# A change to a kernel

A Trainium2 kernel in raw Bass. Each change is traced through the code before it is run; then its result is given, and at the end why.

## The inputs

From the reference program:

~~~python
kernel_name = 'mk_rec_standalone_d1_rec_r8_0d7084'
~~~

The reference program's inputs, by name, type and shape:

~~~text
r_conts: float32 [2048, 13]
r_cates: int32 [2048, 26]
L0_rec_combs: float32 [2048, 741]
L0_rec_emb_table: float32 [12500, 64]
L0_rec_W1: float32 [3237, 1024]
L0_rec_b1: float32 [1024]
L0_rec_ln1_g: float32 [1024]
L0_rec_ln1_b: float32 [1024]
L0_rec_W2: float32 [1024, 1024]
L0_rec_b2: float32 [1024]
L0_rec_ln2_g: float32 [1024]
L0_rec_ln2_b: float32 [1024]
L0_rec_Wout: float32 [1024, 1]
L0_rec_bout: float32 [1]
~~~

## The kernel

This version passes the check below. Parts that the changes do not touch are left out, as marked.

~~~python
from contextlib import ExitStack
import numpy as np
import concourse.bass as bass
from concourse import mybir
F32 = mybir.dt.float32
F32R = mybir.dt.float32r
I32 = mybir.dt.int32
U32 = mybir.dt.uint32
ALU = mybir.AluOpType
ACT = mybir.ActivationFunctionType
P = 128
BATCH = 2048
TILES = BATCH // P
CONT = 13
CATE = 26
FIELDS = CONT + CATE
DIM = 64
VOCAB = 12500
HID = 1024
HALF = HID // 2
EPS = 1e-5
PAIR_ROW0 = FIELDS * DIM
EK = CATE * DIM // P
CC = CONT * CATE
NN = CONT * (CONT - 1) // 2
CONT_AT = CC + NN
FT = 3
PART = CONT_AT + CONT + 1 - FT * P
PART_PAD = 59
PACKED = FT * P + PART_PAD
V_AT = CONT_AT - FT * P
CATE_PAIRS = CATE * (CATE - 1) // 2
NF = 6
FK = 1
KT = EK + NF
# ... lines 36 to 38 left out
Y_PART = 2
Y_PARTS = K2 // Y_PART
GROUPS = ((0, 4), (4, 7), (7, 10), (10, 13))
NG = len(GROUPS)
SAMPLES = 4
QUAD = 32
E_ROWS = QUAD - CATE
E_LOW = CONT - E_ROWS
E_COLS = CONT + E_LOW
E_SLOTS = E_COLS // SAMPLES
MOVE = CATE + E_SLOTS
WIDE = MOVE * SAMPLES
STEPS = P // SAMPLES // 2
FILLS = 4
PER_FILL = STEPS // FILLS
V_TILES = (CONT + 1) // 2
V_FIRST = (V_TILES - 1, 0, 1, 2)
V_BEHIND = {9: 3, 10: 4, 11: 5}
TABLE_BEHIND = 6
V_LAST = 5
IN_FLIGHT = 4
COPIES = 4
COPY_ROWS = VOCAB // COPIES
COPY_RUN = 25
STEADY = (0, "own 1", 1, 2, 3, "factor prev", 4, "own 2", "late prev", 13, 14, "own 3", 15, 16, 17, 18, 5,
          "gram 0", 6, "gram 1", 7, "gram 2", 8, "gram 3", 9, 10, "next 0", 11, 12)
FIRST = (0, 1, 2, 3, "own 1", 4, 5, 6, "v 3", "own 2", "v 4", 7, 8, "v 5", "own 3", 9, 10, "gram 0", "gram 1", 11,
         "gram 2", "gram 3", "next 0", 12)
SECOND = (0, 1, 2, 3, "factor prev", "own 1", 13, 14, 4, "late prev", 15, 5, 6, "own 2", 16, 17, 18, 7, "own 3", 8, 9,
          "gram 0", "gram 1", 10, "gram 2", "gram 3", 11, "next 0", 12)
LAST = (0, "own 1", 1, 2, 3, "factor prev", 4, "own 2", "late prev", 13, 14, 15, "own 3", 16, 17, 18, 5,
        "gram 0", 6, "gram 1", 7, "gram 2", 8, "gram 3", 9, 10, 11, "factor", 12)
EMB_WAIT = {a: g + 1 for g, (a, b) in enumerate(GROUPS)}
def cont_at(i):
    return i * (FIELDS - 1) - i * (i - 1) // 2
def cate_at(f):
    return f * (CATE - 1) - f * (f - 1) // 2
def nn_at(i):
    return i * (CONT - 1) - i * (i - 1) // 2
def feature_tiles():
    cate0 = PAIR_ROW0 + CONT_AT
    return [(s, PAIR_ROW0 + P * s) for s in range(FT)] + [(FT + 1, cate0), (FT + 2, cate0 + P)]
def mixed_tile():
    left = CATE_PAIRS - 2 * P
    even, row = left // 16 * 16, PAIR_ROW0 + CONT_AT + 2 * P
    return [(0, CONT_AT - FT * P, PAIR_ROW0 + FT * P), (PART_PAD, even, row),
            (PART_PAD + even, left - even, row + even), (PART, PART_PAD - PART, PAIR_ROW0)]
def feature_rows():
    return np.arange(VOCAB, VOCAB + P, dtype=np.int32).reshape(P, FK)
def build(nc, conts, cates, emb, W1, b1, g1, be1, W2, b2, g2, be2, Wout, bout, rows, out):
    table = nc.dram_tensor("table_scratch", (VOCAB + P, DIM), F32, kind="Internal").ap()
    h1_dram = nc.dram_tensor("h1_scratch", (P, TILES, HID), F32, kind="Internal").ap()
    with ExitStack() as memory:
        def sb(name, shape, dt=F32, ctx=memory):
            return ctx.enter_context(nc.sbuf_tensor(name, shape, dt))
        def sem(name):
            return memory.enter_context(nc.semaphore(name))
        raw = ExitStack()
        raw_hi = [sb(f"raw_hi{k}", [P, HID], F32, raw) for k in range(KT)]
        raw_lo = [sb(f"raw_lo{k}", [P, HID], F32, raw) for k in range(KT)]
        spare = sb("spare", [P, 2 * STEPS * P], F32, raw)
# ... lines 100 to 107 left out
        x_hl = sb("x_hl", [P, 2, EK, P], F32R)
        xb = sb("xb", [P, CATE * DIM])
        dots = sb("dots", [P, CATE, QUAD])
        chosen = dots[:, :, :].rearrange("p g b -> p (g b)")[:, 0:CATE_PAIRS]
        parts = dots[:, EK:CATE, :].rearrange("p g b -> p (g b)")
        vbd = parts[:, 0:V_TILES * CONT].rearrange("p (n i) -> p n i", i=CONT)
        e_cols = parts[:, 128:128 + E_COLS]
        e_low = parts[:, 160:160 + 4 * SAMPLES]
        feats = sb("feats", [P, PACKED])
        h1_row = sb("h1_row", [P, HID])
        pairs = h1_row[:, 0:CATE * QUAD].rearrange("p (g b) -> p g b", b=QUAD)
        conts_sb = sb("conts_sb", [P, TILES * CONT])
        c1 = sb("c1", [P, CONT])
        idx_all = sb("idx_all", [P, TILES * CATE], U32)
        idx = idx_all[:, 0:2 * CATE].rearrange("p (x f) -> p x f", x=2)
        rows_sb = sb("rows_sb", [P, FK], I32)
        limit = sb("limit", [P, FK])
        last_row = sb("last_row", [P, DIM])
        ee_bc = sb("ee_bc", [P, NN])
        ident = sb("ident", [P, P])
        small = sb("small", [P, 4 * 4])
        bn = small[:, 0:12].rearrange("p (h s) -> p h s", h=2)
        mv = small[:, 12:14]
        bout_bc = small[:, 14:15]
        st = sb("st", [P, 8])
        logit, prob = conts_sb[:, 0:TILES], conts_sb[:, TILES:2 * TILES]
        g1_col = sb("g1_col", [P, K2])
        be1_col = sb("be1_col", [P, K2])
        spare_at = [0]
        def lent(n):
            spare_at[0] += n
            return spare[:, spare_at[0] - n:spare_at[0]]
        cates_sb = lent(TILES * CATE).bitcast(I32)
        cates_f = lent(TILES * CATE)
        shift = lent(TILES * CATE)
        eT = lent(CONT)
        ee = lent(NN)[0:DIM, :]
        ones = lent(P)[0:DIM, :]
        e13 = lent(2 * DIM)[0:CONT, :].rearrange("p (a d) -> p a d", a=2)
        y_hi = w1_hi[:, 0:2, :].rearrange("p a (k b) -> p a k b", k=K2)
        y_lo = w1_lo[:, 0:2, :].rearrange("p a (k b) -> p a k b", k=K2)
        h1 = raw_hi[2:4]
        y = raw_lo[2][:, :].rearrange("p (k b) -> p k b", k=K2)
        h2 = raw_lo[3][:, :]
        w2_hi, w2_lo = w1_hi[:, W2_AT:W2_AT + K2, :], w1_lo[:, W2_AT:W2_AT + K2, :]
        n2 = raw_lo[12:14]
        a2 = raw_lo[14:16]
        r2 = raw_lo[16][:, :]
        b2_bc, g2_bc, be2_bc, wout_bc = [raw_hi[k][:, :] for k in range(12, 16)]
        def pb(name):
            return memory.enter_context(nc.psum_tensor(name, [P, 2, HALF], F32))
        acc = [pb("acc0"), pb("acc1")]
        tr = pb("tr")
        gr = pb("gr")
        cates_in = sem("cates_in")
        conts_in = sem("conts_in")
        e13_in = sem("e13_in")
        rows_in = sem("rows_in")
        last_row_in = sem("last_row_in")
        filled = sem("filled")
        table_in = [sem(f"table_in{n}") for n in range(COPIES)]
        last_rows_in = sem("last_rows_in")
        idx_step = sem("idx_step")
        idx_done = sem("idx_done")
        ident_ready = sem("ident_ready")
        w1_in = [sem(f"w1_in{k}") for k in range(KT)]
        v_rows_in = [sem(f"v_rows_in{n}") for n in range(V_TILES)]
        b1_in = sem("b1_in")
        v_in = sem("v_in")
        w1_rounded = sem("w1_rounded")
        w1_split = sem("w1_split")
        v_done = sem("v_done")
        eT_ready = sem("eT_ready")
        setup = sem("setup")
        vbd_ready = sem("vbd_ready")
        s_ready = sem("s_ready")
        setup_done = sem("setup_done")
        gathered = [sem(f"gathered{g}") for g in range(NG)]
        trans_ready = sem("trans_ready")
        ts_hi = sem("ts_hi")
        ts_lo = sem("ts_lo")
        conts_done = sem("conts_done")
        cc_turned = sem("cc_turned")
        cc_whole = sem("cc_whole")
        feat_done = sem("feat_done")
# ... lines 193 to 232 left out
        prob_done = sem("prob_done")
        out_done = sem("out_done")
        passed = sem("passed")
        LN_STEPS = 8
        def at(x):
            return slice(x, x + 1) if isinstance(x, int) else bass.ds(x, 1)
        block = memory.enter_context(nc.Block())
        def stands_alone(eng):
            eng.sem_inc(passed, 1)
        def t_bank(g):
            return (tr[:, 0, :], gr[:, 1, :])[g % 2]
        def gram_part(q, s):
            banks = (gr, tr)[q % 2][QUAD * s:QUAD * (s + 1), :, 0:PER_FILL * WIDE]
            return banks.rearrange("p u (c g s) -> p s u c g", c=PER_FILL, s=SAMPLES)[:, s, :, :, 0:CATE]
        def cc_part(q, half):
            at = slice(half * P // 2, (half + 1) * P // 2)
            banks = (gr, tr)[q % 2][at, :, 0:PER_FILL * WIDE].rearrange("p u (c w) -> p u c w", c=PER_FILL)
            to = cc_dots[at, :, :].rearrange("p e (u j) -> p u j e", u=2)
            return to[:, :, PER_FILL * q:PER_FILL * (q + 1), :], banks[:, :, :, SAMPLES * CATE:WIDE]
        def dots_part(q, s):
            to = dots[QUAD * s:QUAD * (s + 1), :, :].rearrange("p g (u j) -> p u j g", u=2)
            return to[:, :, PER_FILL * q:PER_FILL * (q + 1), :]
        def still_to(h, a, b, of):
            return g_still[DIM * h:DIM * (h + 1), :, of + 2 * a:2 * b:2].rearrange("p (j s) f -> p s j f", s=SAMPLES)
        def still_from(a, b, of):
            return x_hl[DIM * of:DIM * (of + 1), 0, a:b, :].rearrange("p k (s j) -> p s j k", s=SAMPLES)
        def still_psum(g, of):
            a, b = GROUPS[g]
            bank = t_bank(g)[DIM * of:DIM * (of + 1), 0:(b - a) * P]
            return bank.rearrange("p (k s j) -> p s j k", k=b - a, s=SAMPLES)
        def move_part(n, of, to):
            a, b = GROUPS[n]
            return (g_move[DIM * to:DIM * (to + 1), of + 2 * a:2 * b:2, :],
                    x_hl[DIM * of:DIM * (of + 1), 0, a:b, :])
        def late_view(h):
            return f_slots[:, h, FT:NF, :].rearrange("p k b -> p (k b)")
        def late_psum():
            return gr[:, 0, 0:3 * P]
        def factor_view(h):
            return f_slots[:, h, 0:FT, :].rearrange("p k b -> p (k b)")
        def factor_psum():
            return tr[:, 1, 0:FT * P]
        def tail_view(h):
            return f_slots[0:PART_PAD, h, FT, :]
        def tail_psum():
            return gr[0:PART_PAD, 0, 3 * P:4 * P]
        def sums2(par):
            return acc[par]
        def load_h1(eng, x, par):
            if not isinstance(x, int) or x >= 2:
                eng.wait_ge(t2_ready, x - 1)
                stands_alone(eng)
            eng.dma_start(h1[par][:, :], h1_dram[:, at(x), :].rearrange("p o n -> p (o n)")).then_inc(h1_in[par], 16)
        def v_rows(n):
            m = min(P, CONT * DIM - n * P)
            return raw_hi[EK + n][0:m, :] if n < NF else h1_row[0:m, :]
        @block.sync
        def _(sp):
            sp.dma_start(e13[:, 0, :], emb[0:CONT, :]).then_inc(e13_in, 16)
            sp.dma_start(last_row[:, :], emb[VOCAB - 1:VOCAB, :].to_broadcast([P, DIM])).then_inc(last_row_in, 16)
            sp.dma_start(e13[:, 1, :], emb[0:CONT, :]).then_inc(e13_in, 16)
            def v_load(n):
                return v_rows(n), W1[n * P:n * P + v_rows(n).shape[0], :], v_rows_in[n]
            def table_copy(n):
                part = slice(n * COPY_ROWS, (n + 1) * COPY_ROWS)
                runs = [t[part, :].rearrange("(a r) d -> a (r d)", r=COPY_RUN) for t in (table, emb)]
                return runs[0], runs[1], table_in[n]
            loads = [v_load(n) for n in V_FIRST]
            for k in range(EK):
                row = (CONT + 2 * k) * DIM
                loads.append((raw_lo[k][:, :], W1[row:row + P, :], w1_in[k]))
                if k in V_BEHIND:
                    loads.append(v_load(V_BEHIND[k]))
                if k == TABLE_BEHIND:
                    loads += [table_copy(n) for n in range(COPIES)]
            sp.dma_start(raw_lo[EK + FT][PART - 1:PART, :], b1.unsqueeze(0)).then_inc(b1_in, 16)
            for s, row in feature_tiles():
                loads.append((raw_lo[EK + s][:, :], W1[row:row + P, :], w1_in[EK + s]))
            for n, (to, of, landed) in enumerate(loads):
                if n == 2 * IN_FLIGHT:
                    sp.wait_ge(last_row_in, 16)
                    sp.dma_start(table[VOCAB:VOCAB + P, :], last_row[:, :]).then_inc(last_rows_in, 16)
                if n >= IN_FLIGHT:
                    sp.wait_ge(loads[n - IN_FLIGHT][2], 16)
                sp.dma_start(to, of).then_inc(landed, 16)
            for at_row, n, row in mixed_tile():
                sp.dma_start(raw_lo[EK + FT][at_row:at_row + n, :], W1[row:row + n, :]).then_inc(w1_in[EK + FT], 16)
            sp.wait_ge(acc_ready, 2)
            with nc.allow_non_contiguous_dma(reason="a parameter to each partition"):
                sp.dma_start(g1_col[:, :], g1.rearrange("(n p) -> p n", p=P)).then_inc(g1_in, 16)
                sp.dma_start(be1_col[:, :], be1.rearrange("(n p) -> p n", p=P)).then_inc(g1_in, 16)
            sp.dma_start(bout_bc[:, :], bout.unsqueeze(0).to_broadcast([P, 1])).then_inc(g1_in, 16)
            sp.wait_ge(w1_free, 4)
            sp.wait_ge(h1_out, 16 * 2)
            load_h1(sp, 0, 0)
            load_h1(sp, 1, 1)
            for k in range(K2):
                sp.wait_ge(w1_free, W2_AT + k + 1)
                sp.dma_start(raw_lo[W2_AT + k][:, :], W2[k * P:k * P + P, :]).then_inc(w2_in[k], 16)
            sp.wait_ge(w1_free, 16)
            sp.dma_start(b2_bc, b2.unsqueeze(0).to_broadcast([P, HID])).then_inc(par_in, 16)
            sp.dma_start(g2_bc, g2.unsqueeze(0).to_broadcast([P, HID])).then_inc(par_in, 16)
            sp.dma_start(be2_bc, be2.unsqueeze(0).to_broadcast([P, HID])).then_inc(par_in, 16)
            sp.dma_start(wout_bc, Wout.rearrange("n o -> o n").to_broadcast([P, HID])).then_inc(par_in, 16)
            sp.wait_ge(h1_out, 16 * (TILES - 1))
            with sp.Fori(0, (TILES - 4) // 2) as i:
                for u in range(2):
                    load_h1(sp, 2 * i + (2 + u), u)
            load_h1(sp, TILES - 2, 0)
            sp.wait_ge(h1_out, 16 * TILES)
            load_h1(sp, TILES - 1, 1)
            sp.wait_ge(prob_done, 1)
            sp.dma_start(out.rearrange("(p x) o -> p (x o)", x=TILES), prob[:, :]).then_inc(out_done, 16)
            sp.wait_ge(out_done, 16)
        @block.gpsimd
        def _(pool):
            nc.gpsimd.memset(ident[:, :], 0.0).then_inc(ident_ready, 1)
            pool.wait_ge(ident_ready, 1)
            nc.gpsimd.affine_select(out=ident[:, :], in_=ident[:, :], compare_op=ALU.not_equal, fill=1.0,
                                    base=0, pattern=[[-1, P]], channel_multiplier=1).then_inc(ident_ready, 1)
            def progress(x, f):
# ... lines 354 to 359 left out
                elif f == 14:
                    pool.wait_ge(trans_ready, NG * x)
                    stands_alone(pool)
                elif f in (21, 23, 25):
                    pool.wait_ge(gram_ready, FILLS * (x - 1) + (f - 19) // 2)
                    stands_alone(pool)
            def table_whole():
                for n in range(COPIES):
                    pool.wait_ge(table_in[n], 16)
                pool.wait_ge(last_rows_in, 16)
            def gather(x, par, first=False, tied=False):
                pool.wait_ge(idx_done, x + 1)
                stands_alone(pool)
                for g, (a, b) in enumerate(GROUPS):
                    bounded = first and g < NG - 1
                    if bounded:
                        pool.wait_ge(filled, g + 1)
                    elif first:
                        pool.wait_ge(idx_done, 2)
                        table_whole()
                    else:
                        pool.wait_ge(trans_ready, NG * (x - 1) + g + 1)
                        stands_alone(pool)
                    for f in range(2 * a, 2 * b):
# ... lines 384 to 398 left out
            def affine2(x, par):
                pool.wait_ge(n2_ready, x + 1)
                if not isinstance(x, int) or x >= 2:
                    pool.wait_ge(logit_done, x - 1)
                nc.gpsimd.tensor_tensor(a2[par][:, :], n2[par][:, :], g2_bc, ALU.mult).then_inc(a2_mul, 1)
                pool.wait_ge(a2_mul, x + 1)
                nc.gpsimd.tensor_tensor(a2[par][:, :], a2[par][:, :], be2_bc, ALU.add).then_inc(a2_ready, 1)
            pool.wait_ge(par_in, 16 * 4)
            for x in range(2):
# ... lines 408 to 412 left out
        def _(pe):
            def three(o, a, b, w, v, first, last):
                nc.tensor.matmul(o, a, w, start=first, stop=False)
                nc.tensor.matmul(o, a, v, start=False, stop=False)
                return nc.tensor.matmul(o, b, w, start=False, stop=last)
            def stationary(h, kt):
                return x_hl[:, h, kt, :] if kt < EK else f_slots[:, h, kt - EK, :]
            def half_k_tile(par, kt, h):
                return three(acc[par][:, h, :], stationary(0, kt), stationary(1, kt),
                             w1_hi[:, kt, h * HALF:(h + 1) * HALF],
                             w1_lo[:, kt, h * HALF:(h + 1) * HALF], kt == 0, kt == KT - 1)
            def transpose_group(x, g, first=False):
                a, b = GROUPS[g]
                n = 16 * 2 * (b - a)
                pe.wait_ge(gathered[g], n * x + n)
                if g >= 2:
                    pe.wait_ge(xg_lo, NG * x + g - 1)
                elif not first:
                    all_taken(x - 1)
                for kt in range(a, b):
                    last = nc.tensor.transpose(t_bank(g)[:, (kt - a) * P:(kt - a + 1) * P],
                                               xb[:, kt * P:(kt + 1) * P], ident[:, :])
                last.then_inc(trans_ready, 1)
            def all_taken(x):
                pe.wait_ge(taken_act, FILLS * x + FILLS)
                pe.wait_ge(taken_dve, FILLS * x + FILLS)
            def factor(x):
                pe.wait_ge(feat_done, x + 1)
                all_taken(x)
                for t in range(FT):
                    last = nc.tensor.transpose(tr[:, 1, t * P:(t + 1) * P], feats[:, t * P:(t + 1) * P], ident[:, :])
                last.then_inc(f_trans, 1)
            def late(x):
                pe.wait_ge(chosen_done, x + 1)
                for n, a in enumerate((CATE_PAIRS - P, 0, P)):
                    nc.tensor.transpose(gr[:, 0, n * P:(n + 1) * P], chosen[:, a:a + P], ident[:, :])
                nc.tensor.transpose(gr[0:PART_PAD, 0, 3 * P:4 * P], feats[:, FT * P:PACKED],
                                    ident[:, :]).then_inc(l_trans, 1)
            def gram(x, q, first=False):
                if q >= 2:
# ... lines 453 to 457 left out
                else:
                    pe.wait_ge(xg_hi, NG * x + NG)
                    pe.wait_ge(xg_lo, NG * x + NG)
                    if not first:
                        pe.wait_ge(tail_lo, x)
                for c in range(PER_FILL):
                    for u in range(2):
                        j = STEPS * u + PER_FILL * q + c
                        to = (gr, tr)[q % 2][:, u, c * WIDE:(c + 1) * WIDE]
                        last = nc.tensor.matmul(to, g_still[:, SAMPLES * j:SAMPLES * (j + 1), :].rearrange("p s f -> p (s f)"),
                                                g_move[:, :, j:P:P // SAMPLES], start=True, stop=True)
                last.then_inc(gram_ready, 1)
            pe.wait_ge(ident_ready, 2)
            pe.wait_ge(e13_in, 32)
            nc.tensor.transpose(tr[:, 0, 0:CONT], e13[:, :, :].rearrange("p a d -> p (a d)"),
                                ident[0:CONT, 0:CONT]).then_inc(eT_ready, 1)
            pe.wait_ge(vbd_ready, 1)
            nc.tensor.matmul(tr[:, 1, 0:NN], ones, ee, start=True, stop=True).then_inc(s_ready, 1)
            def v_product(n):
                pe.wait_ge(v_rows_in[n], 16)
                rows_n = v_rows(n)
                for h in range(2):
                    done = nc.tensor.matmul(acc[1][0:CONT, h, :], vbd[0:rows_n.shape[0], n, :],
                                            rows_n[:, h * HALF:(h + 1) * HALF],
                                            start=n == V_FIRST[0], stop=n == V_LAST)
                if n == V_LAST:
                    done.then_inc(v_done, 1)
            for n in V_FIRST:
                v_product(n)
            pe.wait_ge(setup_done, 1)
            transpose_group(0, 0, first=True)
            def share(x, what, first, last):
                if what == "own 1":
                    transpose_group(x, 1, first)
                elif what == "own 2":
                    transpose_group(x, 2)
                elif what == "own 3":
                    transpose_group(x, 3)
                elif what in ("v 3", "v 4", "v 5"):
                    v_product(int(what[-1]))
                elif what in ("gram 0", "gram 1", "gram 2", "gram 3"):
                    gram(x, int(what[-1]), first)
# ... lines 500 to 507 left out
            def k_tile(x, par, kt):
                if kt in EMB_WAIT:
                    pe.wait_ge(ts_lo, NG * x + EMB_WAIT[kt])
                if kt == EK:
                    pe.wait_ge(f_lo, x + 1)
                if kt == EK + FT:
                    pe.wait_ge(tail_lo, x + 1)
                for h in range(2):
                    done = half_k_tile(par, kt, h)
                if kt == KT - 1:
                    done.then_inc(acc_ready, 1)
                return done
# ... lines 520 to 547 left out
            def transpose2(x, par):
                t = tr if par == 0 else gr
                if isinstance(x, int) and x < 2:
                    pe.wait_ge(*((f_lo, TILES), (tail_lo, TILES))[par])
                pe.wait_ge(h1_in[par], 8 * x + 16 - 8 * par)
                if not isinstance(x, int) or x >= 2:
                    pe.wait_ge(y_ready, K2 * (x - 1))
                for k in range(K2):
                    last = nc.tensor.transpose(t[:, k // 4, (k % 4) * P:(k % 4 + 1) * P],
                                               h1[par][:, k * P:(k + 1) * P], ident[:, :])
                last.then_inc(t2_ready, 1)
# ... lines 559 to 591 left out
            with pe.Fori(0, (TILES - 4) // 2) as i:
                for u in range(2):
                    iteration(2 * i + (3 + u), 1 - u)
            iteration(TILES - 1, 1, LAST, last=True)
            product2(1, 1)
            product2(2, 0)
            product2(3, 1)
            with pe.Fori(0, (TILES - 6) // 2) as i:
                for u in range(2):
                    product2(2 * i + (4 + u), u)
            product2(TILES - 2, 0)
            product2(TILES - 1, 1, last=True)
        @block.scalar
        def _(act):
            def h1_store(x):
                act.wait_ge(norm_act, x + 1)
                act.wait_ge(norm_dve, x + 1)
                stands_alone(act)
                act.dma_start(h1_dram[:, at(x), :].rearrange("p o n -> p (o n)"), h1_row[:, :]).then_inc(h1_out, 16)
            act.dma_start(cates_sb, cates.rearrange("(p x) f -> p (x f)", x=TILES)).then_inc(cates_in, 16)
            act.dma_start(rows_sb[:, :], rows).then_inc(rows_in, 16)
            act.dma_start(conts_sb[:, :], conts.rearrange("(p x) f -> p (x f)", x=TILES)).then_inc(conts_in, 16)
            def split_group(x, g):
                a, b = GROUPS[g]
                n = (b - a) * P
                act.wait_ge(trans_ready, NG * x + g + 1)
                nc.scalar.copy(x_hl[:, 0, a:b, :].rearrange("p k b -> p (k b)"), t_bank(g)[:, 0:n]).then_inc(ts_hi, 1)
            def still_copies(x, n):
                a, b = GROUPS[n]
                act.wait_ge(ts_hi, NG * x + n + 1)
                for of in range(2):
                    nc.scalar.copy(still_to(0, a, b, of), still_from(a, b, of))
            def move_copies(x, n, which=(0, 1, 2, 3)):
                for m in which:
                    to, x_hi = move_part(n, m // 2, m % 2)
                    last = nc.scalar.mul(to, x_hi, 2.0) if m % 2 else nc.scalar.copy(to, x_hi)
                if which[-1] == 3:
                    last.then_inc(xg_hi, 1)
            def gram_copies(x, n):
                still_copies(x, n)
                move_copies(x, n)
            def factor_hi(x):
                act.wait_ge(f_trans, x + 1)
                nc.scalar.copy(factor_view(0), factor_psum()).then_inc(f_hi, 1)
            def late_features_hi(x):
                act.wait_ge(l_trans, x + 1)
                nc.scalar.copy(late_view(0), late_psum()).then_inc(late_hi, 1)
            def tail_features_hi(x):
                act.wait_ge(late_lo, x + 1)
                nc.scalar.copy(tail_view(0), tail_psum()).then_inc(tail_hi, 1)
            def take_dots(x, q, first=False):
                act.wait_ge(gram_ready, FILLS * x + q + 1)
                if q == 0 and not first:
                    act.wait_ge(l_trans, x)
                for s in range(2):
                    nc.scalar.mul(dots_part(q, s), gram_part(q, s), 0.5)
                nc.scalar.copy(*cc_part(q, 0)).then_inc(taken_act, 1)
            def root(x):
                act.wait_ge(ln, LN_STEPS * x + 3)
                nc.scalar.activation(st[:, 1:2], st[:, 0:1], ACT.Sqrt).then_inc(sqrt_done, 1)
            def norm1(x, par, rooted=False):
                if not rooted:
                    root(x)
                act.wait_ge(ln, LN_STEPS * x + 8)
                act.wait_ge(chosen_done, x + 1)
                if not isinstance(x, int) or x >= 1:
                    act.wait_ge(h1_out, 16 * x)
                nc.scalar.activation(h1_row[:, 0:HALF], acc[par][:, 0, :], ACT.Identity,
                                     bias=st[:, 7:8], scale=st[:, 6:7]).then_inc(norm_act, 1)
            def w1_hi_part(k):
                act.wait_ge(w1_in[k], 16 * (len(mixed_tile()) if k == EK + FT else 1))
                if k == EK + FT:
                    act.wait_ge(b1_in, 16)
                    act.wait_ge(v_in, 1)
                nc.scalar.copy(w1_hi[:, k, :], raw_lo[k][:, :]).then_inc(w1_rounded, 1)
            def w1_hi_parts(*ks):
                for k in ks:
                    w1_hi_part(k)
            def fill(g):
                a, b = GROUPS[g]
                to = xb[:, 2 * a * DIM:2 * b * DIM].rearrange("p (f d) -> p f d", d=DIM)
                nc.scalar.copy(to, last_row[:, :].unsqueeze(1).to_broadcast([P, 2 * (b - a), DIM])).then_inc(filled, 1)
            act.wait_ge(last_row_in, 16)
            for g in range(NG - 1):
                fill(g)
            w1_hi_parts(0, 1, 2, 3, 4, 5)
            split_group(0, 0)
            w1_hi_part(6)
            act.wait_ge(setup_done, 1)
            gram_copies(0, 0)
            split_group(0, 1)
            gram_copies(0, 1)
            w1_hi_parts(7, 8)
            def copy_v():
                act.wait_ge(v_done, 1)
                nc.scalar.copy(raw_lo[EK + FT][V_AT:V_AT + CONT, :],
                               acc[1][0:CONT, :, :].rearrange("p h n -> p (h n)")).then_inc(v_in, 1)
            def w2_hi_part(k):
                act.wait_ge(w2_in[k], 16)
                nc.scalar.copy(w2_hi[:, k, :], raw_lo[W2_AT + k][:, :]).then_inc(w2_hi_done, 1)
            def last_features(x):
                factor_hi(x)
                act.wait_ge(w1_free, W2_AT)
                for k in range(W2_EARLY):
                    w2_hi_part(k)
                late_features_hi(x)
                tail_features_hi(x)
# ... lines 699 to 772 left out
            def y_round(x, par, n):
                part = slice(Y_PART * n, Y_PART * (n + 1))
                act.wait_ge(y_ready, K2 * x + Y_PART * (n + 1))
                nc.scalar.copy(y_hi[:, par, part, :], y[:, part, :]).then_inc(y_hi_done, 1)
            def norm2(x, par):
                root(x + TILES)
                act.wait_ge(ln, LN_STEPS * x + (LN_STEPS * TILES + 8))
                if not isinstance(x, int) or x >= 2:
                    act.wait_ge(a2_mul, x - 1)
                nc.scalar.activation(n2[par][:, :], h2, ACT.Identity,
                                     bias=st[:, 7:8], scale=st[:, 6:7]).then_inc(n2_ready, 1)
# ... lines 784 to 803 left out
            nc.scalar.activation(prob[:, :], logit[:, :], ACT.Sigmoid, bias=bout_bc[:, 0:1]).then_inc(prob_done, 1)
        @block.vector
        def _(dve):
            TT = nc.vector.tensor_tensor
            TS = nc.vector.tensor_scalar
            STT = nc.vector.scalar_tensor_tensor
            done = [0]
            def step(ins):
                done[0] += 1
                ins.then_inc(setup, 1)
            def spread(view, at, *dims):
                return bass.AP(view.tensor, view.offset + at, [view.ap[0], *[list(d) for d in dims]])
            def indices(x, par):
                dve.wait_ge(idx_step, 8)
                nc.vector.tensor_copy(idx[:, par, :].unsqueeze(1),
                                      idx_all[:, :].rearrange("p (x f) -> p x f", f=CATE)[:, at(x), :]
                                      ).then_inc(idx_done, 1)
            dve.wait_ge(cates_in, 16)
            def index_chain(n, a, b, to, most, count=idx_step):
                f, s = cates_f[:, a:b], shift[:, a:b]
                nc.vector.tensor_copy(f, cates_sb[:, a:b]).then_inc(idx_step, 1)
                dve.wait_ge(idx_step, n + 1)
                TS(s, f, 0.0, float(VOCAB), ALU.is_lt, ALU.mult).then_inc(idx_step, 1)
                dve.wait_ge(idx_step, n + 2)
                TT(f, f, s, ALU.add).then_inc(idx_step, 1)
                dve.wait_ge(idx_step, n + 3)
                TS(to.bitcast(I32), f, 0.0, most, ALU.max, ALU.min).then_inc(count, 1)
            bounded = 2 * GROUPS[NG - 1][0]
            index_chain(0, 0, bounded, idx[:, 0, 0:bounded], float(VOCAB), idx_done)
            dve.wait_ge(rows_in, 16)
            nc.vector.tensor_copy(limit[:, :], rows_sb[:, :]).then_inc(idx_step, 1)
            index_chain(4, bounded, TILES * CATE, idx_all[:, bounded:TILES * CATE], limit[:, 0:1])
            dve.wait_ge(idx_step, 8)
            dve.sem_inc(idx_done, 1)
            step(nc.vector.memset(parts[:, 128:192], 0.0))
            step(nc.vector.memset(vbd[:, :, :], 0.0))
            step(nc.vector.memset(ones, 1.0))
            step(nc.vector.memset(feats[:, CONT_AT + CONT:CONT_AT + CONT + 1], 1.0))
            step(nc.vector.memset(feats[:, CONT_AT + CONT + 1:PACKED], 0.0))
            dve.wait_ge(eT_ready, 1)
            step(nc.vector.tensor_copy(eT, tr[:, 0, 0:CONT]))
            dve.wait_ge(setup, done[0])
            vflat = vbd[:, :, :].rearrange("p n i -> p (n i)")
            hop = CONT + 2
            nc.vector.tensor_copy(vflat[0:DIM, 0::hop], eT[0:DIM, 0::2])
            nc.vector.tensor_copy(vflat[DIM:P, 1::hop], eT[DIM:P, 1::2])
            for i in range(CONT - 1):
                last = TS(ee[:, nn_at(i):nn_at(i + 1)], eT[0:DIM, i + 1:CONT], eT[0:DIM, i:i + 1], None, ALU.mult)
            last.then_inc(vbd_ready, 1)
            nc.vector.tensor_copy(e_cols[0:DIM, 0:CONT], eT[0:DIM, :])
            step(nc.vector.tensor_copy(e_cols[DIM:P, 0:CONT], eT[DIM:P, :]))
            def constant_columns(k):
                to = g_move[:, CATE + k, :].rearrange("p (s j) -> p s j", s=SAMPLES)
                of = e_cols[:, SAMPLES * k:SAMPLES * (k + 1)]
                return nc.vector.tensor_copy(to, of.unsqueeze(2).to_broadcast([P, SAMPLES, P // SAMPLES]))
            dve.wait_ge(setup, done[0])
            for k in range(3):
                constant_columns(k)
            step(constant_columns(3))
            dve.wait_ge(setup, done[0])
            step(TT(e_low[0:DIM, :].rearrange("p (k s) -> p k s", s=SAMPLES),
                    e_cols[0:DIM, 0:4 * SAMPLES].rearrange("p (k s) -> p k s", s=SAMPLES),
                    g_move[0:DIM, CATE:CATE + 4, 0:P:P // SAMPLES].bitcast(F32), ALU.subtract))
            dve.wait_ge(setup, done[0])
            step(nc.vector.tensor_copy(e_cols[0:DIM, CONT:E_COLS], e_low[0:DIM, 0:E_LOW]))
            dve.wait_ge(setup, done[0])
            constant_columns(3)
            step(constant_columns(4))
            dve.wait_ge(s_ready, 1)
            dve.wait_ge(setup, done[0])
            nc.vector.tensor_copy(ee_bc[:, :], tr[:, 1, 0:NN])
            TS(g_still[0:DIM, :, CATE:QUAD], e_low[0:DIM, E_LOW:CONT].unsqueeze(1).to_broadcast([DIM, P, E_ROWS]),
               2.0, None, ALU.mult)
            nc.vector.memset(g_still[DIM:P, :, CATE:QUAD].bitcast(F32), 0.0).then_inc(setup_done, 1)
            def split_group(x, g):
                a, b = GROUPS[g]
                n = (b - a) * P
                dve.wait_ge(ts_hi, NG * x + g + 1)
                TT(x_hl[:, 1, a:b, :].rearrange("p k b -> p (k b)"), t_bank(g)[:, 0:n],
                   x_hl[:, 0, a:b, :].rearrange("p k b -> p (k b)").bitcast(F32), ALU.subtract).then_inc(ts_lo, 1)
            def still_low(x, g):
                a, b = GROUPS[g]
                dve.wait_ge(ts_hi, NG * x + g + 1)
                for of in range(2):
                    last = TT(still_to(1, a, b, of), still_psum(g, of), still_from(a, b, of).bitcast(F32), ALU.subtract)
                last.then_inc(xg_lo, 1)
            def w1_lo_part(k):
                dve.wait_ge(w1_rounded, k + 1)
                if k >= 1:
                    dve.wait_ge(w1_split, k)
                TT(w1_lo[:, k, :], raw_lo[k][:, :], w1_hi[:, k, :].bitcast(F32),
                   ALU.subtract).then_inc(w1_split, 1)
            def cont_features(x, first=False):
                if first:
                    dve.wait_ge(conts_in, 16)
                else:
                    dve.wait_ge(l_trans, x)
                    dve.wait_ge(feat_done, x)
                row = conts_sb[:, :].rearrange("p (x f) -> p x f", f=CONT)[:, at(x), :]
                nc.vector.tensor_copy(feats[:, CONT_AT:CONT_AT + CONT].unsqueeze(1), row)
                nc.vector.tensor_copy(c1[:, :].unsqueeze(1), row).then_inc(conts_done, 1)
                dve.wait_ge(conts_done, x + 1)
                for i in range(CONT - 1):
                    STT(feats[:, cont_at(i):cont_at(i) + CONT - 1 - i], ee_bc[:, nn_at(i):nn_at(i + 1)],
                        c1[:, i:i + 1], c1[:, i + 1:CONT], ALU.mult, ALU.mult)
            def turn_dots(x):
                dve.wait_ge(taken_act, FILLS * x + FILLS)
                dve.wait_ge(taken_dve, FILLS * x + FILLS)
                if not isinstance(x, int) or x >= 1:
                    dve.wait_ge(h1_out, 16 * x)
                nc.vector.transpose(pairs[:, :, :], dots[:, :, :]).then_inc(pairs_done, 1)
                nc.vector.transpose(cc_rows[:, :, :], cc_dots[:, :, :]).then_inc(cc_turned, 1)
            def cate_features(x):
                dve.wait_ge(pairs_done, x + 1)
                dve.wait_ge(cc_turned, x + 1)
                TT(cc_rows[:, 0:E_LOW, 0:CATE], cc_rows[:, 0:E_LOW, 0:CATE], cc_rows[:, CONT:E_COLS, 0:CATE], ALU.add)
                TT(cc_rows[:, E_LOW:CONT, 0:CATE], cc_rows[:, E_LOW:CONT, 0:CATE],
                   pairs[:, :, CATE:QUAD].rearrange("p f i -> p i f"), ALU.add).then_inc(cc_whole, 1)
                dve.wait_ge(cc_whole, x + 1)
                for i in range(0, CONT, 2):
# ... lines 924 to 929 left out
            def factor_lo(x):
                dve.wait_ge(f_hi, x + 1)
                TT(factor_view(1), factor_psum(), factor_view(0).bitcast(F32),
                   ALU.subtract).then_inc(f_lo, 1)
            def late_features_lo(x):
                dve.wait_ge(late_hi, x + 1)
                TT(late_view(1), late_psum(), late_view(0).bitcast(F32),
                   ALU.subtract).then_inc(late_lo, 1)
            def tail_features_lo(x):
                dve.wait_ge(tail_hi, x + 1)
                TT(tail_view(1), tail_psum(), tail_view(0).bitcast(F32), ALU.subtract).then_inc(tail_lo, 1)
            def take_dots(x, q, first=False):
                dve.wait_ge(gram_ready, FILLS * x + q + 1)
                if q == 0 and not first:
                    dve.wait_ge(l_trans, x)
                for s in range(2, SAMPLES):
                    TS(dots_part(q, s), gram_part(q, s), 0.5, None, ALU.mult)
                nc.vector.tensor_copy(*cc_part(q, 1)).then_inc(taken_dve, 1)
            def cate_pairs(x):
                dve.wait_ge(pairs_done, x + 1)
                S = pairs[:, :, :]
                for f in range(CATE - 1):
                    last = TT(chosen[:, cate_at(f):cate_at(f + 1)], S[:, f, f + 1:CATE], S[:, f + 1:CATE, f], ALU.add)
                last.then_inc(chosen_done, 1)
            def layer_norm(x, rows, used, between=None, after_mean=None, behind_root=None):
                b = LN_STEPS * x
                for h in range(2):
# ... lines 957 to 961 left out
                stands_alone(dve)
                nc.vector.bn_aggr(mv[:, :], bn[:, :, :].rearrange("p h s -> p (h s)")).then_inc(ln, 1)
                dve.wait_ge(ln, b + 2)
                TS(st[:, 0:1], mv[:, 1:2], EPS, None, ALU.add).then_inc(ln, 1)
                if after_mean is not None:
                    after_mean()
                if behind_root is not None:
                    behind_root()
                dve.wait_ge(sqrt_done, x + 1)
                nc.vector.reciprocal(st[:, 2:3], st[:, 1:2]).then_inc(ln, 1)
                dve.wait_ge(ln, b + 4)
                STT(st[:, 3:4], st[:, 2:3], st[:, 2:3], st[:, 0:1], ALU.mult, ALU.mult).then_inc(ln, 1)
                dve.wait_ge(ln, b + 5)
                TS(st[:, 4:5], st[:, 3:4], -0.5, 1.5, ALU.mult, ALU.add).then_inc(ln, 1)
                dve.wait_ge(ln, b + 6)
                if used is not None:
                    dve.wait_ge(*used)
                TT(st[:, 6:7], st[:, 2:3], st[:, 4:5], ALU.mult).then_inc(ln, 1)
                dve.wait_ge(ln, b + 7)
                if after_mean is not None:
                    return
                STT(st[:, 7:8], mv[:, 0:1], -1.0, st[:, 6:7], ALU.mult, ALU.mult).then_inc(ln, 1)
            def norm1(x, par, behind_root=None):
                dve.wait_ge(acc_ready, x + 1)
                first = isinstance(x, int) and x == 0
                layer_norm(x, acc[par], None if first else (norm_act, x), behind_root=behind_root)
                dve.wait_ge(chosen_done, x + 1)
                if not first:
                    dve.wait_ge(h1_out, 16 * x)
                TS(h1_row[:, HALF:HID], acc[par][:, 1, :], mv[:, 0:1], st[:, 6:7],
                   ALU.subtract, ALU.mult).then_inc(norm_dve, 1)
            def w1_lo_parts(*ks):
                for k in ks:
                    w1_lo_part(k)
# ... lines 996 to 1003 left out
            def w2_lo_part(k):
                dve.wait_ge(w2_hi_done, k + 1)
                TT(w2_lo[:, k, :], raw_lo[W2_AT + k][:, :], w2_hi[:, k, :].bitcast(F32),
                   ALU.subtract).then_inc(w2_done, 1)
            def last_features(x):
                turn_dots(x)
                cate_features(x)
                factor_lo(x)
                cate_pairs(x)
                w2_lo_part(0)
                late_features_lo(x)
                tail_features_lo(x)
                w2_lo_part(1)
# ... lines 1017 to 1083 left out
            def split_y(x, par):
                for n in range(Y_PARTS):
                    part = slice(Y_PART * n, Y_PART * (n + 1))
                    dve.wait_ge(y_hi_done, Y_PARTS * x + n + 1)
                    TT(y_lo[:, par, part, :], y[:, part, :], y_hi[:, par, part, :].bitcast(F32),
                       ALU.subtract).then_inc(y_split, 1)
            def add_b2(x, par):
                dve.wait_ge(acc2_ready, x + 1)
                if not isinstance(x, int) or x >= 1:
                    dve.wait_ge(n2_ready, x)
                TT(h2.rearrange("p (h n) -> p h n", h=2), sums2(par)[:, :, :],
                   b2_bc.rearrange("p (h n) -> p h n", h=2), ALU.add).then_inc(h2_done, 1)
            def norm2(x):
                dve.wait_ge(h2_done, x + 1)
                layer_norm(x + TILES, h2.rearrange("p (h n) -> p h n", h=2), None)
            def last_sums(x, par):
                def half(h):
                    if h == 0:
                        dve.wait_ge(first_half, 1)
                    else:
                        dve.wait_ge(acc2_ready, x + 1)
                    TT(h2[:, h * HALF:(h + 1) * HALF], sums2(par)[:, h, :], b2_bc[:, h * HALF:(h + 1) * HALF],
                       ALU.add).then_inc(half_sum, 1)
                    dve.wait_ge(half_sum, h + 1)
                dve.wait_ge(a2_mul, x)
                layer_norm(x + TILES, h2.rearrange("p (h n) -> p h n", h=2), None, half, lambda: centred(x, par))
            def centred(x, par):
                STT(a2[par][:, :], h2, mv[:, 0:1], g2_bc, ALU.subtract, ALU.mult).then_inc(a2_mul, 1)
            def affine2_whole(x, par, first=True):
                dve.wait_ge(a2_ready, x)
                if first:
                    centred(x, par)
                dve.wait_ge(a2_mul, x + 1)
                STT(a2[par][:, :], a2[par][:, :], st[:, 6:7], be2_bc, ALU.mult, ALU.add).then_inc(a2_ready, 1)
            def product_out(x, par):
                dve.wait_ge(a2_ready, x + 1)
                if not isinstance(x, int) or x >= 1:
                    dve.wait_ge(logit_done, x)
                STT(r2, a2[par][:, :], 0.0, wout_bc, ALU.max, ALU.mult,
                    accum_out=logit[:, at(x)]).then_inc(logit_done, 1)
# ... lines 1124 to 1151 left out
_INS = ["r_conts", "r_cates", "L0_rec_emb_table", "L0_rec_W1", "L0_rec_b1", "L0_rec_ln1_g", "L0_rec_ln1_b",
        "L0_rec_W2", "L0_rec_b2", "L0_rec_ln2_g", "L0_rec_ln2_b", "L0_rec_Wout", "L0_rec_bout"]
def kernel(**inputs):
# ... lines 1155 to 1158 left out
    for name in _INS:
        a = np.ascontiguousarray(inputs[name])
        arrays[f"in_{name}"] = a
        args.append(nc.dram_tensor(f"in_{name}", a.shape, mybir.dt.from_np(a.dtype), kind="ExternalInput").ap())
    arrays["feature_rows"] = feature_rows()
    args.append(nc.dram_tensor("feature_rows", (P, FK), I32, kind="ExternalInput").ap())
    args.append(nc.dram_tensor("out", (BATCH, 1), F32, kind="ExternalOutput").ap())
# ... lines 1166 to 1169 left out
~~~

## The check

Each version is built for the chip and then run in the instruction-level simulator with its race detector on. The run must end, and the outputs must be finite and agree with the reference within bounds. A version can fail by a data race, a semaphore race, a deadlock, NaN or inf, wrong values, a read of memory that it has not written, or a refusal by the build. The simulator fills memory that was never written with NaN and refuses most reads of bytes that still belong to an earlier tile.

## Change 1, to the kernel above

~~~diff
--- before.py
+++ after.py
@@ -123,6 +123,7 @@
         rows_sb = sb("rows_sb", [P, FK], I32)
         limit = sb("limit", [P, FK])
         last_row = sb("last_row", [P, DIM])
+        last_col = sb("last_col", [DIM, 1])
         ee_bc = sb("ee_bc", [P, NN])
         ident = sb("ident", [P, P])
         small = sb("small", [P, 4 * 4])
@@ -163,7 +164,9 @@
         conts_in = sem("conts_in")
         e13_in = sem("e13_in")
         rows_in = sem("rows_in")
-        last_row_in = sem("last_row_in")
+        last_col_in = sem("last_col_in")
+        last_spread = sem("last_spread")
+        last_row_done = sem("last_row_done")
         filled = sem("filled")
         table_in = [sem(f"table_in{n}") for n in range(COPIES)]
         last_rows_in = sem("last_rows_in")
@@ -180,6 +183,7 @@
         eT_ready = sem("eT_ready")
         setup = sem("setup")
         vbd_ready = sem("vbd_ready")
+        ee_ready = sem("ee_ready")
         s_ready = sem("s_ready")
         setup_done = sem("setup_done")
         gathered = [sem(f"gathered{g}") for g in range(NG)]
@@ -239,6 +243,8 @@
         block = memory.enter_context(nc.Block())
         def stands_alone(eng):
             eng.sem_inc(passed, 1)
+        def last_psum():
+            return gr[:, 0, 0:DIM]
         def t_bank(g):
             return (tr[:, 0, :], gr[:, 1, :])[g % 2]
         def gram_part(q, s):
@@ -288,9 +294,9 @@
             return raw_hi[EK + n][0:m, :] if n < NF else h1_row[0:m, :]
         @block.sync
         def _(sp):
+            with nc.allow_non_contiguous_dma(reason="a row to the partitions"):
+                sp.dma_start(last_col[:, :], emb[VOCAB - 1:VOCAB, :].rearrange("o d -> d o")).then_inc(last_col_in, 16)
             sp.dma_start(e13[:, 0, :], emb[0:CONT, :]).then_inc(e13_in, 16)
-            sp.dma_start(last_row[:, :], emb[VOCAB - 1:VOCAB, :].to_broadcast([P, DIM])).then_inc(last_row_in, 16)
-            sp.dma_start(e13[:, 1, :], emb[0:CONT, :]).then_inc(e13_in, 16)
             def v_load(n):
                 return v_rows(n), W1[n * P:n * P + v_rows(n).shape[0], :], v_rows_in[n]
             def table_copy(n):
@@ -305,12 +311,15 @@
                     loads.append(v_load(V_BEHIND[k]))
                 if k == TABLE_BEHIND:
                     loads += [table_copy(n) for n in range(COPIES)]
-            sp.dma_start(raw_lo[EK + FT][PART - 1:PART, :], b1.unsqueeze(0)).then_inc(b1_in, 16)
             for s, row in feature_tiles():
                 loads.append((raw_lo[EK + s][:, :], W1[row:row + P, :], w1_in[EK + s]))
             for n, (to, of, landed) in enumerate(loads):
+                if n == IN_FLIGHT:
+                    sp.dma_start(rows_sb[:, :], rows).then_inc(rows_in, 16)
+                    sp.dma_start(conts_sb[:, :], conts.rearrange("(p x) f -> p (x f)", x=TILES)).then_inc(conts_in, 16)
+                    sp.dma_start(raw_lo[EK + FT][PART - 1:PART, :], b1.unsqueeze(0)).then_inc(b1_in, 16)
                 if n == 2 * IN_FLIGHT:
-                    sp.wait_ge(last_row_in, 16)
+                    sp.wait_ge(last_row_done, 1)
                     sp.dma_start(table[VOCAB:VOCAB + P, :], last_row[:, :]).then_inc(last_rows_in, 16)
                 if n >= IN_FLIGHT:
                     sp.wait_ge(loads[n - IN_FLIGHT][2], 16)
@@ -468,11 +477,13 @@
                                                 g_move[:, :, j:P:P // SAMPLES], start=True, stop=True)
                 last.then_inc(gram_ready, 1)
             pe.wait_ge(ident_ready, 2)
+            pe.wait_ge(last_col_in, 16)
+            nc.tensor.transpose(last_psum(), last_col[:, :].to_broadcast([DIM, P]),
+                                ident[0:DIM, 0:DIM]).then_inc(last_spread, 1)
             pe.wait_ge(e13_in, 32)
             nc.tensor.transpose(tr[:, 0, 0:CONT], e13[:, :, :].rearrange("p a d -> p (a d)"),
                                 ident[0:CONT, 0:CONT]).then_inc(eT_ready, 1)
             pe.wait_ge(vbd_ready, 1)
-            nc.tensor.matmul(tr[:, 1, 0:NN], ones, ee, start=True, stop=True).then_inc(s_ready, 1)
             def v_product(n):
                 pe.wait_ge(v_rows_in[n], 16)
                 rows_n = v_rows(n)
@@ -482,7 +493,10 @@
                                             start=n == V_FIRST[0], stop=n == V_LAST)
                 if n == V_LAST:
                     done.then_inc(v_done, 1)
-            for n in V_FIRST:
+            v_product(V_FIRST[0])
+            pe.wait_ge(ee_ready, 1)
+            nc.tensor.matmul(tr[:, 1, 0:NN], ones, ee, start=True, stop=True).then_inc(s_ready, 1)
+            for n in V_FIRST[1:]:
                 v_product(n)
             pe.wait_ge(setup_done, 1)
             transpose_group(0, 0, first=True)
@@ -609,8 +623,7 @@
                 stands_alone(act)
                 act.dma_start(h1_dram[:, at(x), :].rearrange("p o n -> p (o n)"), h1_row[:, :]).then_inc(h1_out, 16)
             act.dma_start(cates_sb, cates.rearrange("(p x) f -> p (x f)", x=TILES)).then_inc(cates_in, 16)
-            act.dma_start(rows_sb[:, :], rows).then_inc(rows_in, 16)
-            act.dma_start(conts_sb[:, :], conts.rearrange("(p x) f -> p (x f)", x=TILES)).then_inc(conts_in, 16)
+            act.dma_start(e13[:, 1, :], emb[0:CONT, :]).then_inc(e13_in, 16)
             def split_group(x, g):
                 a, b = GROUPS[g]
                 n = (b - a) * P
@@ -670,10 +683,11 @@
             def fill(g):
                 a, b = GROUPS[g]
                 to = xb[:, 2 * a * DIM:2 * b * DIM].rearrange("p (f d) -> p f d", d=DIM)
-                nc.scalar.copy(to, last_row[:, :].unsqueeze(1).to_broadcast([P, 2 * (b - a), DIM])).then_inc(filled, 1)
-            act.wait_ge(last_row_in, 16)
+                nc.scalar.copy(to, last_psum().unsqueeze(1).to_broadcast([P, 2 * (b - a), DIM])).then_inc(filled, 1)
+            act.wait_ge(last_spread, 1)
             for g in range(NG - 1):
                 fill(g)
+            nc.scalar.copy(last_row[:, :], last_psum()).then_inc(last_row_done, 1)
             w1_hi_parts(0, 1, 2, 3, 4, 5)
             split_group(0, 0)
             w1_hi_part(6)
@@ -814,42 +828,33 @@
             def spread(view, at, *dims):
                 return bass.AP(view.tensor, view.offset + at, [view.ap[0], *[list(d) for d in dims]])
             def indices(x, par):
-                dve.wait_ge(idx_step, 8)
+                dve.wait_ge(idx_step, 5)
                 nc.vector.tensor_copy(idx[:, par, :].unsqueeze(1),
                                       idx_all[:, :].rearrange("p (x f) -> p x f", f=CATE)[:, at(x), :]
                                       ).then_inc(idx_done, 1)
-            dve.wait_ge(cates_in, 16)
-            def index_chain(n, a, b, to, most, count=idx_step):
-                f, s = cates_f[:, a:b], shift[:, a:b]
-                nc.vector.tensor_copy(f, cates_sb[:, a:b]).then_inc(idx_step, 1)
-                dve.wait_ge(idx_step, n + 1)
-                TS(s, f, 0.0, float(VOCAB), ALU.is_lt, ALU.mult).then_inc(idx_step, 1)
-                dve.wait_ge(idx_step, n + 2)
-                TT(f, f, s, ALU.add).then_inc(idx_step, 1)
-                dve.wait_ge(idx_step, n + 3)
-                TS(to.bitcast(I32), f, 0.0, most, ALU.max, ALU.min).then_inc(count, 1)
-            bounded = 2 * GROUPS[NG - 1][0]
-            index_chain(0, 0, bounded, idx[:, 0, 0:bounded], float(VOCAB), idx_done)
-            dve.wait_ge(rows_in, 16)
-            nc.vector.tensor_copy(limit[:, :], rows_sb[:, :]).then_inc(idx_step, 1)
-            index_chain(4, bounded, TILES * CATE, idx_all[:, bounded:TILES * CATE], limit[:, 0:1])
-            dve.wait_ge(idx_step, 8)
-            dve.sem_inc(idx_done, 1)
             step(nc.vector.memset(parts[:, 128:192], 0.0))
             step(nc.vector.memset(vbd[:, :, :], 0.0))
             step(nc.vector.memset(ones, 1.0))
             step(nc.vector.memset(feats[:, CONT_AT + CONT:CONT_AT + CONT + 1], 1.0))
             step(nc.vector.memset(feats[:, CONT_AT + CONT + 1:PACKED], 0.0))
+            def wrapped(n, a, b, to):
+                x, s = cates_sb[:, a:b], shift[:, a:b]
+                TS(s, x, 0.0, float(VOCAB), ALU.is_lt, ALU.mult).then_inc(idx_step, 1)
+                dve.wait_ge(idx_step, n + 1)
+                return STT(to, x, -float(VOCAB), s, ALU.max, ALU.add)
+            bounded = 2 * GROUPS[NG - 1][0]
+            dve.wait_ge(cates_in, 16)
+            wrapped(0, 0, bounded, idx[:, 0, 0:bounded].bitcast(I32)).then_inc(idx_done, 1)
             dve.wait_ge(eT_ready, 1)
             step(nc.vector.tensor_copy(eT, tr[:, 0, 0:CONT]))
             dve.wait_ge(setup, done[0])
             vflat = vbd[:, :, :].rearrange("p n i -> p (n i)")
             hop = CONT + 2
             nc.vector.tensor_copy(vflat[0:DIM, 0::hop], eT[0:DIM, 0::2])
-            nc.vector.tensor_copy(vflat[DIM:P, 1::hop], eT[DIM:P, 1::2])
+            nc.vector.tensor_copy(vflat[DIM:P, 1::hop], eT[DIM:P, 1::2]).then_inc(vbd_ready, 1)
             for i in range(CONT - 1):
                 last = TS(ee[:, nn_at(i):nn_at(i + 1)], eT[0:DIM, i + 1:CONT], eT[0:DIM, i:i + 1], None, ALU.mult)
-            last.then_inc(vbd_ready, 1)
+            last.then_inc(ee_ready, 1)
             nc.vector.tensor_copy(e_cols[0:DIM, 0:CONT], eT[0:DIM, :])
             step(nc.vector.tensor_copy(e_cols[DIM:P, 0:CONT], eT[DIM:P, :]))
             def constant_columns(k):
@@ -875,6 +880,14 @@
             TS(g_still[0:DIM, :, CATE:QUAD], e_low[0:DIM, E_LOW:CONT].unsqueeze(1).to_broadcast([DIM, P, E_ROWS]),
                2.0, None, ALU.mult)
             nc.vector.memset(g_still[DIM:P, :, CATE:QUAD].bitcast(F32), 0.0).then_inc(setup_done, 1)
+            dve.wait_ge(rows_in, 16)
+            nc.vector.tensor_copy(limit[:, :], rows_sb[:, :]).then_inc(idx_step, 1)
+            rest = slice(bounded, TILES * CATE)
+            wrapped(2, bounded, TILES * CATE, cates_f[:, rest]).then_inc(idx_step, 1)
+            dve.wait_ge(idx_step, 4)
+            TS(idx_all[:, rest].bitcast(I32), cates_f[:, rest], limit[:, 0:1], None, ALU.min).then_inc(idx_step, 1)
+            dve.wait_ge(idx_step, 5)
+            dve.sem_inc(idx_done, 1)
             def split_group(x, g):
                 a, b = GROUPS[g]
                 n = (b - a) * P
~~~

### Trace

1. The hunks, in order.
 - New `last_col` [64,1], 4 bytes per partition.
 - `last_row_in` gives way to `last_col_in`, `last_spread` and `last_row_done`; `ee_ready` is new.
 - `last_psum()` names `gr[:, 0, 0:64]`.
 - SP loads `last_col` first, drops `last_row` and `e13[:, 1]`, moves b1, rows and conts to n == 4, and waits `last_row_done` at n == 8.
 - PE adds a transpose of `last_col` and moves the `ones`/`ee` matmul behind the first `v_product`.
 - ACT loads `e13[:, 1]`; `fill` reads PSUM; a copy makes `last_row`.
 - DVE: `indices` waits 5. `index_chain` is replaced by `wrapped`, whose second use (`rest`) stands behind the `g_still` memset. `vbd_ready` comes earlier and `ee_ready` follows the products.

2. `last_col`: a 64-element column, written by the first SP DMA. PE waits `last_col_in` 16 and `ident_ready` 2. The transpose takes in [64,128] (step 0), identity [64,64] and out [128,64] in fp32. Row p of the result is the embedding row for every p, and 64 fp32 fit one bank.

3. Does anything else touch gr bank 0 while ACT reads it? Transpose group 1 uses `gr[:, 1, :]`, the other bank, and `v_product` uses acc[1]. Gram 0 writes gr bank 0, but it waits `xg_hi` 4, which ACT raises after the fills and after the `last_row` copy in its FIFO. ACT's `act.wait_ge(last_spread, 1)` orders the read after the transpose. This place closes.

4. `last_row`: ACT writes it and raises `last_row_done`; SP waits 1 before sending it to table rows VOCAB onward. Could that wait form a cycle? ACT needs `last_spread`, PE needs pool's `ident_ready` and `last_col_in`, and that DMA is issued ahead of every SP wait. There is no cycle.

5. `e13_in`: one DMA from SP and one from ACT, 32 in all, and PE waits 32. As the Trainium skill's DMA page says, only the full count means the data landed, and 32 is the full count of both.

6. SP at n == 4 issues rows, conts and b1 before `wait_ge(loads[0][2], 16)`. b1 goes to row PART-1 = 45 of `raw_lo[16]`. The mixed tile fills rows 0-31, 59 onward and 46-58, and V fills 32-44, so the rows are disjoint. `w1_hi_part(16)` still waits `b1_in` and `v_in`.

7. `vbd_ready` now rides on the second `vflat` copy. The first copy precedes it in the strict FIFO of VectorE, and the memset of `vbd` is behind `setup`. PE then runs `v_product(6)` (64 rows of `h1_row`, loads[0]). It waits `ee_ready`, raised by the twelfth product, before reading `ee`; `ones` was counted in `setup`. `s_ready` follows, and DVE needs it only before `ee_bc`. No cycle arises.

8. Index arithmetic. For x = -5, s = 12500 and max(x,-12500)+s = 12495. For x = 7, the result is 7. For x = -20000, the result is 0, as before. The upper clamp of the first 20 columns is gone; the bounded gather's lines are left out, so the bound there is not decided here. Counts: TS makes `idx_step` 1, wait 1; limit makes 2; TS makes 3, wait 3; STT makes 4, wait 4; TS makes 5, wait 5. `idx_done` goes 1, then 2. The counting closes.

9. Who owns the bytes of `cates_sb`, `cates_f` and `shift` at the new place? They come from `lent`, out of `spare`, words 0-415, 416-831 and 832-1247 of 4096. `spare` is taken in `raw`, a separate ExitStack from `memory`, like `raw_hi` and `raw_lo`. The lines that allocate `w1_hi`, `g_still`, `g_move` and `f_slots` are left out, so what follows the raw stack must be inferred from sizes.

10. Sizes: `raw_hi` and `raw_lo` are 19 × 4096 bytes each, 155648 together; `spare` is 16384; the sum is 172032. Then x_hl 13312, xb 6656, dots 3328, feats 1772, h1_row 4096, idx_all 1664 and conts_sb 832 bring 203692. The skill's SBUF page gives 224 KiB = 229376 active, about 208 KiB usable. `g_still` is indexed [P, 128 samples, 32], 16384 bytes; `g_move` is [P, 31, 128], 15872 bytes. Both separately would give 235948, above even the active size. So at least one lies on the raw memory. `spare` holds 2·STEPS·P = 4096 words, exactly `g_still`'s 128 × 32, the evident overlay.

11. Was the old order safe under that overlay? Every lent region was consumed first: the whole index chain ended with `dve.wait_ge(idx_step, 8)`, `ones`/`ee` by `s_ready`, `e13` by `eT_ready`, and `eT` by the `setup` waits. Only then came the `g_still` writes, then `setup_done`, and ACT's `act.wait_ge(setup_done, 1)` before `gram_copies(0, 0)`. The old code was safe, and `setup_done` was also the hand-over of the spare bytes.

12. In the new order, `TS(g_still[0:DIM, :, CATE:QUAD]...` and the memset of `g_still[DIM:P, ...]` write words 32p+26 to 32p+31 for p = 0..127. That includes words 26-31, 58-63 and so on up to 415, inside `cates_sb`. Then `wrapped(2, 20, 416, ...)` reads `cates_sb[:, 20:416]` with only `rows_in` waited. Category indices are overwritten by constants, and the read follows a same-engine write with no semaphore, which the VectorE page says the DRAIN does not make safe. `cates_f` and `shift` also write words 436-831 and 852-1247, over the constant columns for p from 13 on.

13. Does a wait hold ACT off those words? ACT passes `setup_done` and runs `still_copies(0, 0)`, which writes columns 0-7 of all 128 samples: words 32-39, 64-71, 864-871 and more. DVE's rest chain reads and writes the same words after raising `setup_done`. ACT waits neither `idx_step` nor `idx_done` here. Nothing orders the two.

14. Were `g_move` the tensor on `spare` instead, `move_copies(0, 0)` would write words 0-1023 from ACT after `setup_done`, with the same unordered pair. The finding holds under either layout.

15. Forecast: the semaphore chains, the PSUM reuse and the wrap arithmetic hold. The moved `rest` chain uses lent memory after its hand-over at `setup_done`. Wrong indices and damaged gram constants would follow, but the unordered accesses between VectorE and ScalarE, and within VectorE, come first under the race detector. The remaining doubt is the left-out allocation lines.

Verdict before the run: it fails with a data race (chance of passing: 10 in 100).

### Result

The version read memory that it had not written, or went out of bounds.

~~~text
RuntimeError: Attempt to read data for sbuf tensor spare (id: 44) accessed memory that's potentially conflicting with
  - g_still (line 93, 
~~~

## Why change 1 failed

Another version passed the same check. Against the failing version:

~~~diff
--- before.py
+++ after.py
@@ -874,12 +874,6 @@
             dve.wait_ge(setup, done[0])
             constant_columns(3)
             step(constant_columns(4))
-            dve.wait_ge(s_ready, 1)
-            dve.wait_ge(setup, done[0])
-            nc.vector.tensor_copy(ee_bc[:, :], tr[:, 1, 0:NN])
-            TS(g_still[0:DIM, :, CATE:QUAD], e_low[0:DIM, E_LOW:CONT].unsqueeze(1).to_broadcast([DIM, P, E_ROWS]),
-               2.0, None, ALU.mult)
-            nc.vector.memset(g_still[DIM:P, :, CATE:QUAD].bitcast(F32), 0.0).then_inc(setup_done, 1)
             dve.wait_ge(rows_in, 16)
             nc.vector.tensor_copy(limit[:, :], rows_sb[:, :]).then_inc(idx_step, 1)
             rest = slice(bounded, TILES * CATE)
@@ -888,6 +882,12 @@
             TS(idx_all[:, rest].bitcast(I32), cates_f[:, rest], limit[:, 0:1], None, ALU.min).then_inc(idx_step, 1)
             dve.wait_ge(idx_step, 5)
             dve.sem_inc(idx_done, 1)
+            dve.wait_ge(s_ready, 1)
+            dve.wait_ge(setup, done[0])
+            nc.vector.tensor_copy(ee_bc[:, :], tr[:, 1, 0:NN])
+            TS(g_still[0:DIM, :, CATE:QUAD], e_low[0:DIM, E_LOW:CONT].unsqueeze(1).to_broadcast([DIM, P, E_ROWS]),
+               2.0, None, ALU.mult)
+            nc.vector.memset(g_still[DIM:P, :, CATE:QUAD].bitcast(F32), 0.0).then_inc(setup_done, 1)
             def split_group(x, g):
                 a, b = GROUPS[g]
                 n = (b - a) * P
~~~

The message names a read of `spare` whose bytes now belong to `g_still`. In the printed code, the likely read is the first instruction of `wrapped(2, bounded, TILES * CATE, cates_f[:, rest])`. Its `TS(s, x, 0.0, float(VOCAB), ALU.is_lt, ALU.mult)` reads `cates_sb[:, 20:416]`, which `lent` cut from `spare`.

Just before it, VectorE wrote `g_still[0:DIM, :, CATE:QUAD]` and `g_still[DIM:P, :, CATE:QUAD]`. If `g_still` starts where `spare` does, these writes cover words 32p+26 to 32p+31 per partition, the last inside `cates_sb` being 410 to 415. The indices were therefore overwritten before their last read. The message supplies the deciding rule: the simulator refuses most reads of bytes through an older tensor once a newer one has written them, unless the older one has written them again.

The repair moves the `rest` chain, up to `dve.sem_inc(idx_done, 1)`, ahead of the `g_still` writes and of `setup_done`. The category values are then consumed first, and ACT, held by `act.wait_ge(setup_done, 1)`, writes `g_still` only afterwards. That cures the fault. In the first kernel `index_chain` stood at the head of the DVE block, which protected the same bytes.

A chip would be harmed too, by the code's own order: the indices in the overwritten words would come from constants and zeros, and the chain's writes would damage `g_still`. Not run.

The trace in hindsight. Steps 9 to 12 reached the cause; step 15 chose the wrong kind of failure. It says the unordered accesses "come first under the race detector" without checking that order. Step 12 had already placed the `cates_sb` read after the `g_still` writes on one queue. That is certain on every schedule, and the check states a kindred rule, a refusal to read bytes that still belong to an earlier tile; the message shows that it also guards bytes taken by a newer tensor. The race with ACT in step 13 needs later instructions and should have ranked below it.

For the chip, step 12 also overstates the missing semaphore. `nc.vector.tensor_copy(limit[:, :], ...)` stands between the memset and the read, and the VectorE page says that one intervening op removes the stale read. The harm is the overwrite itself.

Step 14's alternative layout fails: the message names `g_still`.

The race of step 13 is absent from the passing version, where `setup_done` follows the chain. The dropped upper clamp of step 8 remains there, and that version passed.

To carry over. When a setup chain is moved later, find which of its operands are lent from a shared buffer, and check that every read precedes the first write of the tensor that takes those bytes. If a same-queue read of overwritten bytes is certain, rank the ownership refusal above a cross-engine race on them.
